# A change to a kernel

A Trainium2 kernel in raw Bass. Each change is traced through the code before it is run; then its result is given, and at the end why.

## The inputs

The reference program's inputs, by name, type and shape:

~~~text
x: float32 [128, 32, 128]
cond_1024: float32 [128, 128]
L0_cond_Wm: float32 [128, 768]
L0_cond_bm: float32 [768]
L0_cond_Lam_re: float32 [32]
L0_cond_Lam_im: float32 [32]
L0_cond_B_re: float32 [32, 128]
L0_cond_B_im: float32 [32, 128]
L0_cond_C_re: float32 [128, 32]
L0_cond_C_im: float32 [128, 32]
L0_cond_D_diag: float32 [128]
L0_cond_log_step: float32 [32]
L0_cond_Wc: float32 [128, 256]
L0_cond_bc: float32 [256]
L0_cond_W1: float32 [128, 512]
L0_cond_b1: float32 [512]
L0_cond_W2: float32 [512, 128]
L0_cond_b2: float32 [128]
~~~

## The kernel

This version passes the check below. Parts that the changes do not touch are left out, as marked.

~~~python
from contextlib import ExitStack
import numpy as np
import concourse.bass as bass
from concourse import mybir
ALU = mybir.AluOpType
ACT = mybir.ActivationFunctionType
F32 = mybir.dt.float32
F32R = mybir.dt.float32r
I32 = mybir.dt.int32
STEPS = 4
PAIRS = STEPS // 2
LAST_PARTS = [slice(j, j + 1) for j in range(STEPS)]
RING = 3
# ... lines 14 to 26 left out
def conditioned_s5_block(nc, x, cond, Wm, bm, Lam_re, Lam_im, B_re, B_im, C_re, C_im, D_diag,
                         log_step, Wc, bc, W1, b1, W2, b2, out):
    NB, L, D = x.shape
    P = Lam_re.shape[0]
    FF = W1.shape[1]
    NC = L // STEPS
    NF = FF // D
    CW = STEPS * D
    R = 2 * P
    assert NB == D == 128 and P == 32 and CW == PSUM_COLUMNS and NF * D == FF
    with ExitStack() as ctx:
        def sb(name, shape, dt=F32):
            return ctx.enter_context(nc.sbuf_tensor(name, shape, dt))
        def bank(name):
            return ctx.enter_context(nc.psum_tensor(name, [128, PSUM_COLUMNS], F32))
        def sem(name):
            return ctx.enter_context(nc.semaphore(name))
        cond_sb = sb("cond_sb", [NB, D])
        condT = sb("condT", [D, NB])
        wmod = sb("wmod", [D, 8 * D])
        rows = sb("rows", [128, 9 * D])
        ones = sb("ones", [128, 128])
        ident = sb("ident", [128, 128])
        same_part = sb("same_part", [128, R])
# ... lines 51 to 56 stand in the diff
        w1_sb = sb("w1_sb", [D, FF])
        w1_hi = sb("w1_hi", [D, FF], F32R)
        w1_lo = sb("w1_lo", [D, FF], F32R)
        w2_sb = sb("w2_sb", [D, NF, D])
        b2_rows = sb("b2_rows", [64, D])
# ... lines 62 to 65 left out
        shift1T = sb("shift1T", [D, NB])
        gate_a = sb("gate_a", [NB, D])
        gate_d = sb("gate_d", [NB, D])
        d_rows = sb("d_rows", [NB, D])
        d_col = sb("d_col", [D, 1])
        d_diag = sb("d_diag", [D, D])
        scale1 = sb("scale1", [NB, D])
        shift1 = sb("shift1", [NB, D])
# ... lines 74 to 78 left out
        shift_ff = sb("shift_ff", [NB, D])
        scale2 = sb("scale2", [NB, D])
        shift2a = sb("shift2a", [NB, D])
        shift2 = sb("shift2", [NB, D])
        gate_ff = sb("gate_ff", [NB, D])
        lam_rows = sb("lam_rows", [1, 3, 4, P])
# ... lines 85 to 91 stand in the diff
        lam_bar = sb("lam_bar", [128, 2, 2])
        re_sq, im_sq, re_im = (sb(name, [128, 1]) for name in ("re_sq", "im_sq", "re_im"))
        first_sine = sb("first_sine", [1, 1])
        first_gelu = sb("first_gelu", [1, 1])
# ... lines 96 to 111 stand in the diff
        x_shifted = sb("x_shifted", [NB, RING, CW])
        skip_part = sb("skip_part", [NB, RING, CW])
        skip = sb("skip", [NB, RING, CW])
        uT = sb("uT", [D, RING, STEPS, NB])
        z = sb("z", [2 * R, NC, PAIRS, NB])
# ... lines 117 to 123 left out
        h = sb("h", [D, 2, NF, CW])
        y2 = sb("y2", [NB, NC, CW])
        raw_stats = [sb(f"raw_stats{k}", [NB, NC, STEPS, 6]) for k in (1, 2)]
        mean_var = [sb(f"mean_var{k}", [NB, NC, STEPS, 2]) for k in (1, 2)]
        var_eps = [sb(f"var_eps{k}", [NB, NC, STEPS]) for k in (1, 2)]
        neg_mean = [sb(f"neg_mean{k}", [NB, NC, STEPS]) for k in (1, 2)]
        rstd = [sb(f"rstd{k}", [NB, NC, STEPS]) for k in (1, 2)]
        norm_bias = [sb(f"norm_bias{k}", [NB, NC, STEPS]) for k in (1, 2)]
        minus_half = sb("minus_half", [NB, STEPS])
        p_t1, p_t2 = bank("p_t1"), bank("p_t2")
# ... lines 134 to 136 left out
        p_h = [bank("p_h0"), bank("p_h1")]
        p_y = [bank("p_y0"), bank("p_y1")]
        last_banks = [p_y[(NC - 1) % 2], p_c, p_t1, p_b]
        x_landed = [sem(f"x_landed{c}") for c in range(NC)]
        log_step_landed, lam_landed, b_landed, c_landed = (sem("log_step_landed"), sem("lam_landed"), sem("b_landed"),
                                                           sem("c_landed"))
        cond_landed, wmod_a_landed, wmod_landed = sem("cond_landed"), sem("wmod_a_landed"), sem("wmod_landed")
        wc_landed, bm_landed, bc_landed, d_landed = sem("wc_landed"), sem("bm_landed"), sem("bc_landed"), sem("d_landed")
        w1_landed, w2_landed, b1_landed, b2_landed = (sem("w1_landed"), sem("w2_landed"), sem("b1_landed"),
                                                      sem("b2_landed"))
        const_chain, ident_ready = sem("const_chain"), sem("ident_ready")
        ones_ready, ones_r_ready, signs_ready = sem("ones_ready"), sem("ones_r_ready"), sem("signs_ready")
        rows_zeroed = sem("rows_zeroed")
# ... lines 150 to 156 stand in the diff
        bT_odd_zeroed, d_col_landed, d_diag_ready = sem("bT_odd_zeroed"), sem("d_col_landed"), sem("d_diag_ready")
        gate_a_ready, gate_ff_ready, skip_parts_ready = (sem("gate_a_ready"), sem("gate_ff_ready"),
                                                         sem("skip_parts_ready"))
        table_chain = sem("table_chain")
        cT_zeroed, cT_in_psum, cT_ready, b1_col_ready = (sem("cT_zeroed"), sem("cT_in_psum"), sem("cT_ready"),
                                                         sem("b1_col_ready"))
        condT_in_psum, condT_ready = sem("condT_in_psum"), sem("condT_ready")
        modT_in_psum, mod_a_in_psum = sem("modT_in_psum"), sem("mod_a_in_psum")
        mod_b_in_psum, mod_c_in_psum = sem("mod_b_in_psum"), sem("mod_c_in_psum")
        modT_ready, skip_tables_ready = sem("modT_ready"), sem("skip_tables_ready")
        modulation2_ready, ff_tables_ready = sem("modulation2_ready"), sem("ff_tables_ready")
        w1_hi_ready, w1_split = sem("w1_hi_ready"), sem("w1_split")
        b2_hi_ready, b2_split_ready = sem("b2_hi_ready"), sem("b2_split_ready")
        raw_ready, stats_ready = [sem("raw1_ready"), sem("raw2_ready")], [sem("stats1_ready"), sem("stats2_ready")]
# ... lines 171 to 183 left out
        even, odd = slice(0, R), slice(R, 2 * R)
        direct_norm2 = [*range(EARLY), NC - 1]
        def over_steps(table):
            return table[:, :].unsqueeze(1).to_broadcast([128, STEPS, 128])
        def by_parity(ap):
            return ap.rearrange("p (k e d) -> p e k d", e=2, k=PAIRS)
        def steps(ap):
            return ap.rearrange("p (s d) -> p s d", s=STEPS)
        block = ctx.enter_context(nc.Block())
        @block.sync
        def _(sp):
            def load_x(c):
                sp.dma_start(x_sb[:, c, :], x[:, c * STEPS:(c + 1) * STEPS, :].rearrange("b s d -> b (s d)")) \
                  .then_inc(x_landed[c], 16)
            def load_lam(source, k, landed):
                sp.dma_start(lam_rows[:, k, :, :], source.rearrange("(o g p) -> o g p", o=1, g=1)
                             .broadcast_to([1, 4, P])).then_inc(landed, 16)
            load_lam(log_step, 2, log_step_landed)
            load_lam(Lam_im, 1, lam_landed)
# ... lines 203 to 217 stand in the diff
            for row in (0, 32):
                sp.dma_start(b2_rows[row:row + 1, :], b2.rearrange("(o n) -> o n", o=1)).then_inc(b2_landed, 16)
            for c in range(3, NC):
                load_x(c)
            for c in range(NC - 1):
                sp.wait_ge(y2_ready, c + 1)
                sp.dma_start(out[:, c * STEPS:(c + 1) * STEPS, :].rearrange("b s d -> b (s d)"), y2[:, c, :]) \
                  .then_inc(stored, 16)
            for k, part in enumerate(LAST_PARTS):
                sp.wait_ge(y2_ready, NC + k)
                at = slice((NC - 1) * STEPS + part.start, (NC - 1) * STEPS + part.stop)
                sp.dma_start(out[:, at, :].rearrange("b s d -> b (s d)"),
                             y2[:, NC - 1, part.start * D:part.stop * D]).then_inc(stored, 16)
            sp.wait_ge(stored, 16 * (NC - 1 + len(LAST_PARTS)))
        @block.gpsimd
        def _(pool):
            count = {"const": 0}
            def const_link(ins):
                count["const"] += 1
                ins.then_inc(const_chain, 1)
                pool.wait_ge(const_chain, count["const"])
            def mark(table, offsets):
# ... lines 240 to 269 left out
            def scale_skip(c):
                s = c % RING
                pool.wait_ge(n1_ready, STEPS * (c + 1))
# ... lines 273 to 276 left out
            def add_skip(c):
# ... lines 278 to 282 left out
                pool.tensor_tensor(skip[:, s, :], skip_part[:, s, :], x_shifted[:, s, :], ALU.add) \
                    .then_inc(skip_ready, 1)
            def carry_matrices():
                def link(ins, count):
                    ins.then_inc(carry_chain, 1)
                    pool.wait_ge(carry_chain, count)
                by_row = [128, 2, R]
                re, im = lam_bar[:, 0, 0:1], lam_bar[:, 1, 0:1]
                pool.wait_ge(lam_bar_ready, 2)
                pool.tensor_tensor(re_sq[:, :], re, re, ALU.mult)
                pool.tensor_tensor(im_sq[:, :], im, im, ALU.mult)
# ... lines 294 to 300 stand in the diff
                                        lam_bar[:, 1, :].unsqueeze(2).to_broadcast(by_row), ALU.mult), 3)
                pool.tensor_tensor(carry[:, :, :], carry_part[:, :, :], carry_part2[:, :, :], ALU.add) \
                    .then_inc(carry_ready, 1)
            def second_scale():
                pool.wait_ge(ff_tables_ready, 1)
                pool.tensor_tensor(scale2[:, :], scale_c[:, :], scale_ff[:, :], ALU.mult).then_inc(modulation2_ready, 1)
            def second_shift():
                pool.tensor_tensor(shift2a[:, :], shift_c[:, :], scale_ff[:, :], ALU.mult).then_inc(table_chain, 1)
                pool.wait_ge(table_chain, 1)
                pool.tensor_tensor(shift2[:, :], shift_ff[:, :], shift2a[:, :], ALU.add).then_inc(modulation2_ready, 1)
            def shift_w(c):
# ... lines 312 to 314 left out
                pool.tensor_tensor(steps(w[:, c % RING, :]), steps(w_part[:, c % RING, :]), over_steps(shift2), ALU.add) \
                    .then_inc(w_ready, 1)
            def skip_tables():
                pool.wait_ge(skip_parts_ready, 1)
                pool.tensor_tensor(gate_d[:, :], gate_a[:, :], d_rows[:, :], ALU.mult).then_inc(table_chain, 1)
                pool.wait_ge(table_chain, 2)
                pool.tensor_tensor(skip_shift[:, :], shift1[:, :], gate_d[:, :], ALU.mult).then_inc(skip_tables_ready, 1)
                pool.tensor_tensor(skip_scale[:, :], scale1[:, :], gate_d[:, :], ALU.mult).then_inc(skip_tables_ready, 1)
            const_link(pool.memset(ident[:, :], 0.0))
            mark(ident, [0]).then_inc(ident_ready, 1)
# ... lines 325 to 329 left out
            pool.memset(bT_odd[:, 0, :], 0.0).then_inc(bT_odd_zeroed, 1)
# ... lines 331 to 335 left out
            ins = pool.tensor_tensor(other_all[:, :], other_all[:, :], minus_sign[:, :].to_broadcast([128, R]), ALU.mult)
            ins.then_inc(other_ready, 1)
            pool.wait_ge(other_ready, 1)
            pool.affine_select(out=other_part[:, :], in_=other_all[:, :], compare_op=ALU.is_ge, fill=0.0,
                               base=-R, pattern=[[0, R]], channel_multiplier=1)
            pool.dma_start(b1_rows[:, :], b1.rearrange("(f d) -> f d", f=NF)).then_inc(b1_landed, 16)
            pool.memset(cT_pair[:, :], 0.0).then_inc(cT_zeroed, 1)
# ... lines 343 to 377 left out
        def _(dve):
            count = {"chain": 0}
            def note(ins):
                count["chain"] += 1
                return ins.then_inc(chain, 1)
            def link(ins):
                note(ins)
                dve.wait_ge(chain, count["chain"])
            cells = iter(range(128))
            def cell(width=1):
                at = [next(cells) for _ in range(width)]
                return small[:, at[0]:at[-1] + 1]
            def raw_stats_of(k, c, js=range(STEPS)):
# ... lines 391 to 398 left out
                if js[-1] == STEPS - 1:
                    ins.then_inc(raw_ready[k], 1)
            def mean_var_of(k, c):
                dve.wait_ge(raw_ready[k], c + 1)
                for j in range(STEPS):
                    ins = dve.bn_aggr(mean_var[k][:, c, j, :], raw_stats[k][:, c, j, :])
                ins.then_inc(stats_ready[k], 1)
            dve.memset(ones[:, :], 1.0).then_inc(ones_ready, 1)
            dve.memset(rows[:, :], 0.0).then_inc(rows_zeroed, 1)
# ... lines 408 to 418 stand in the diff
            dve.wait_ge(lam_in_psum, 1)
            link(dve.tensor_copy(lam[:, 2:3], p_t1[:, 2:3]))
            lam_re, lam_im, log_dt = (lam[:, k:k + 1] for k in range(3))
            clamped, shifted, whole, f1, f, power = (cell() for _ in range(6))
            f2, f4, s4, s2, s1, f_power = cell(), cell(), cell(4), cell(2), cell(), cell()
            note(dve.tensor_scalar(shifted, log_dt, LOG2E, ROUND, ALU.mult, ALU.add))
            link(dve.tensor_scalar(clamped, log_dt, EXP_FLOOR, None, ALU.max))
            link(dve.tensor_scalar(whole, shifted, ROUND, -126.0, ALU.subtract, ALU.max))
            link(dve.scalar_tensor_tensor(f1, whole, -LN2_HI, clamped, ALU.mult, ALU.add))
            note(dve.scalar_tensor_tensor(f, whole, -LN2_LO, f1, ALU.mult, ALU.add))
            link(dve.tensor_scalar(power.bitcast(I32), whole, 127.0, 2.0 ** 23, ALU.add, ALU.mult))
            note(dve.tensor_tensor(f2, f, f, ALU.mult))
            link(dve.scalar_tensor_tensor(s4, series_odd[:, :], f, series_even[:, :], ALU.mult, ALU.add))
            note(dve.scalar_tensor_tensor(s2, s4[:, 1::2], f2, s4[:, 0::2], ALU.mult, ALU.add))
            note(dve.tensor_tensor(f4, f2, f2, ALU.mult))
            note(dve.tensor_tensor(f_power, f, power, ALU.mult))
            raw_stats_of(0, 0, [0])
            dve.wait_ge(chain, count["chain"])
            note(dve.scalar_tensor_tensor(s1, s2[:, 1:2], f4, s2[:, 0:1], ALU.mult, ALU.add))
            dve.wait_ge(lam_in_psum, 2)
            note(dve.tensor_copy(lam[:, 0:2], p_t2[:, 0:2]))
            dt, theta, decay_log, sq_im, norm2, inv_norm2 = (cell() for _ in range(6))
            raw_stats_of(0, 0, [1])
            dve.wait_ge(chain, count["chain"])
            note(dve.scalar_tensor_tensor(dt, s1, f_power, power, ALU.mult, ALU.add))
            raw_stats_of(0, 0, [2])
            dve.wait_ge(chain, count["chain"])
# ... lines 446 to 449 left out
            dve.wait_ge(chain, count["chain"])
            rounds_s, rounds, a1, a2, a3 = (cell() for _ in range(5))
            shifted, whole, f1, f, power, power_m1 = (cell() for _ in range(6))
            f2, f4, s4, s2, s1, f_power = cell(), cell(), cell(4), cell(2), cell(), cell()
            decay, decay_m1, ratio_re, ratio_im = (cell() for _ in range(4))
            note(dve.tensor_scalar(rounds_s, theta, float(1 / (2 * np.pi)), ROUND, ALU.mult, ALU.add))
            link(dve.tensor_scalar(shifted, decay_log, LOG2E, ROUND, ALU.mult, ALU.add))
            note(dve.tensor_scalar(rounds, rounds_s, ROUND, None, ALU.subtract))
            link(dve.tensor_scalar(whole, shifted, ROUND, None, ALU.subtract))
            mean_var_of(0, 0)
            note(dve.scalar_tensor_tensor(a1, rounds, -TWO_PI_HI, theta, ALU.mult, ALU.add))
            link(dve.scalar_tensor_tensor(f1, whole, -LN2_HI, decay_log, ALU.mult, ALU.add))
            note(dve.scalar_tensor_tensor(a2, rounds, -TWO_PI_MID, a1, ALU.mult, ALU.add))
            link(dve.scalar_tensor_tensor(f, whole, -LN2_LO, f1, ALU.mult, ALU.add))
            note(dve.scalar_tensor_tensor(a3, rounds, -TWO_PI_LO, a2, ALU.mult, ALU.add))
            link(dve.tensor_scalar(power.bitcast(I32), whole, 127.0, 2.0 ** 23, ALU.add, ALU.mult))
            note(dve.tensor_scalar(angles[:, 0:1], a3, -PI_BELOW, PI_BELOW, ALU.max, ALU.min))
            link(dve.scalar_tensor_tensor(s4, series_odd[:, :], f, series_even[:, :], ALU.mult, ALU.add))
            dve.tensor_scalar(angles[:, 1:2], angles[:, 0:1], 0.5, None, ALU.mult).then_inc(angles_ready, 1)
            note(dve.scalar_tensor_tensor(norm2, lam_re, lam_re, sq_im, ALU.mult, ALU.add))
            link(dve.tensor_tensor(f2, f, f, ALU.mult))
            note(dve.tensor_tensor(f4, f2, f2, ALU.mult))
            note(dve.scalar_tensor_tensor(s2, s4[:, 1::2], f2, s4[:, 0::2], ALU.mult, ALU.add))
            note(dve.tensor_tensor(f_power, f, power, ALU.mult))
# ... lines 474 to 486 stand in the diff
            dve.tensor_tensor(lam_bar_im, decay, sin, ALU.mult).then_inc(lam_bar_ready, 1)
            dve.wait_ge(chain, count["chain"])
# ... lines 489 to 506 stand in the diff
                   .then_inc(w1_split, 1)
            def split_b2():
                dve.wait_ge(b2_hi_ready, 1)
                dve.tensor_tensor(b2_split[32:33, :], b2_rows[32:33, :], b2_hi[32:33, :].bitcast(F32), ALU.subtract) \
                   .then_inc(b2_split_ready, 1)
            def scale_input(c):
                dve.wait_ge(n_in_psum, c + 1)
                if c == 0:
                    dve.wait_ge(modT_ready, 1)
                if c >= RING:
                    dve.wait_ge(b_done, PAIRS * (c - RING) + 1)
                dve.tensor_tensor(uT[:, c % RING, :, :], steps(p_t1[:, :]), over_steps(scale1T), ALU.mult) \
                   .then_inc(uT_ready, 1)
            def state(c, k):
                if c == 0 and k == 0:
                    dve.wait_ge(shift_state_ready, 1)
                dve.wait_ge(b_done, PAIRS * c + k + 1)
                inputs = p_t2 if c == 0 and k == 0 else p_b
                dve.tensor_tensor(z[:, c, k, :], inputs[:, k * NB:(k + 1) * NB], shift_state[:, :], ALU.add) \
                   .then_inc(z_ready, 1)
            def gate_state(c):
                dve.wait_ge(c_done, c + 1 if c < EARLY else 2 * (c + 1) - EARLY)
                if c == 0:
                    dve.wait_ge(gate_a_ready, 1)
                outputs = p_c if c < EARLY else p_split
                dve.tensor_tensor(steps(outputs), steps(outputs), over_steps(gate_a), ALU.mult).then_inc(gated_ready, 1)
            def add_state(c):
# ... lines 534 to 537 left out
                if c < EARLY:
                    dve.tensor_tensor(y1[:, c, :], p_c[:, :], skipped, ALU.add).then_inc(y1_ready, 1)
                else:
                    dve.tensor_tensor(by_parity(y1[:, c, :]), p_split.rearrange("p (e k d) -> p e k d", e=2, k=PAIRS),
                                      by_parity(skipped), ALU.add).then_inc(y1_ready, 1)
# ... lines 543 to 549 left out
            def scale_direct_w(c):
# ... lines 551 to 556 left out
                for j in range(STEPS):
                    at = slice(j * D, (j + 1) * D)
                    ins = dve.scalar_tensor_tensor(w_part[:, s, at], y1[:, c, at], mean_var[1][:, c, j, 0:1],
                                                   scale2[:, :], ALU.subtract, ALU.mult)
                ins.then_inc(w_part_ready, 1)
            def shift_direct_w(c):
# ... lines 563 to 567 left out
                for j in range(STEPS):
                    at = slice(j * D, (j + 1) * D)
                    ins = dve.scalar_tensor_tensor(w[:, s, at], w_part[:, s, at], rstd[1][:, c, j:j + 1],
                                                   shift2[:, :], ALU.mult, ALU.add)
                ins.then_inc(w_ready, 1)
            def low_v(c):
                s = c % RING
                if c >= RING:
                    dve.wait_ge(w1_done, NF * (c - RING + 1))
# ... lines 577 to 579 left out
            def add_ff(c):
# ... lines 581 to 585 left out
                dve.tensor_tensor(y2[:, c, :], ff_bank[:, :], y1[:, c, :], ALU.add).then_inc(y2_ready, 1)
            def add_last_ff():
                c = NC - 1
                for k, part in enumerate(LAST_PARTS):
                    at, ff_bank = slice(part.start * D, part.stop * D), last_banks[k]
                    by_step = [128, part.stop - part.start, D]
                    dve.wait_ge(w2_done, NC + k)
                    dve.tensor_tensor(ff_bank[:, at].rearrange("p (s d) -> p s d", d=D),
                                      ff_bank[:, at].rearrange("p (s d) -> p s d", d=D),
                                      gate_ff[:, :].unsqueeze(1).to_broadcast(by_step), ALU.mult) \
                       .then_inc(gated_ff_ready, 1)
                    dve.wait_ge(gated_ff_ready, NC + k)
                    dve.tensor_tensor(y2[:, c, at], ff_bank[:, at], y1[:, c, at], ALU.add).then_inc(y2_ready, 1)
            def raw1(c):
                raw_stats_of(0, c)
            def mean1(c):
                mean_var_of(0, c)
            def raw2(c):
                raw_stats_of(1, c)
            def mean2(c):
# ... lines 606 to 618 stand in the diff
            mean2(0)
            scale_input(1)
            scale_direct_w(0)
            shift_direct_w(0)
            state(1, 0)
# ... lines 624 to 629 stand in the diff
            add_state(1)
            raw2(1)
            mean2(1)
            state(2, 0)
            scale_direct_w(1)
            shift_direct_w(1)
            state(2, 1)
# ... lines 637 to 645 left out
            state(3, 0)
# ... lines 647 to 674 left out
        def _(act):
# ... lines 676 to 679 left out
            def norm1(c):
                if c >= 4:
                    act.wait_ge(n_in_psum, c - 3)
                    act.wait_ge(skip_part_ready, c - 3)
                act.wait_ge(rstd_ready[0], c + 1)
                for j in range(STEPS):
                    at = slice(j * D, (j + 1) * D)
                    nc.scalar.activation(n1[:, c % 4, at], x_sb[:, c, at], ACT.Identity,
                                         bias=norm_bias[0][:, c, j:j + 1], scale=rstd[0][:, c, j:j + 1]) \
                      .then_inc(n1_ready, 1)
            def norm2(c):
# ... lines 691 to 693 left out
                for j in range(STEPS):
                    at = slice(j * D, (j + 1) * D)
                    ins = nc.scalar.activation(n2[:, c % RING, at], y1[:, c, at], ACT.Identity,
                                               bias=norm_bias[1][:, c, j:j + 1], scale=rstd[1][:, c, j:j + 1])
                ins.then_inc(n2_ready, 1)
            def high_v(c):
                act.wait_ge(w_in_psum, c + 1)
                if c >= RING:
                    act.wait_ge(w1_done, NF * (c - RING + 1))
                into = v_first[:, :] if c == 0 else v_hi[:, c % RING, :]
                nc.scalar.copy(into, p_t2[:, :]).then_inc(v_hi_ready, 1)
            def gelu(f, c):
                if f == 0 and c >= 2:
                    act.wait_ge(w2_done, c - 1)
                act.wait_ge(w1_done, NF * c + f + 1)
                nc.scalar.activation(h[:, c % 2, f, :], p_h[f % 2][:, :], ACT.Gelu_apprx_tanh,
                                     bias=b1_col[:, f:f + 1]).then_inc(h_ready, 1)
            act.wait_ge(ones_ready, 1)
            nc.scalar.activation(first_sine[:, :], ones[0:1, 0:1], ACT.Sin)
            act.wait_ge(condT_in_psum, 1)
            nc.scalar.copy(condT[:, :], p_b[:, 0:NB]).then_inc(condT_ready, 1)
# ... lines 715 to 762 stand in the diff
            norm1(3)
            gelu(2, 0)
            gelu(3, 0)
# ... lines 766 to 776 stand in the diff
                gelu(2, i)
                gelu(3, i)
                if i + 1 < NC:
                    high_v(i + 1)
        @block.tensor
        def _(pe):
            def turn(dst, src, k):
                return pe.transpose(dst, src, ident[0:k, 0:k])
            def warm(free_bank, times):
                for _ in range(times):
                    pe.matmul(free_bank[:, 0:D], ident[:, :], ident[:, :], start=True, stop=True)
            def modulation(dst, first, width, bias_landed):
                pe.matmul(dst, condT[:, :], wmod[:, first:first + width], start=True, stop=False)
                pe.wait_ge(bias_landed, 16)
                return pe.matmul(dst, ones[:, :], rows[:, first:first + width], start=False, stop=True)
            def modulation_by_feature(dst, first):
                pe.matmul(dst, wmod[:, first:first + D], condT[:, :], start=True, stop=False)
                pe.wait_ge(bm_landed, 16)
                return pe.matmul(dst, rows[:, first:first + D], ones[:, :], start=False, stop=True)
            def turn_n(c):
                if c >= 1:
                    pe.wait_ge(uT_ready, c)
                for j in range(STEPS):
                    pe.wait_ge(n1_ready, STEPS * c + j + 1)
                    last = turn(p_t1[:, j * D:(j + 1) * D], n1[:, c % 4, j * D:(j + 1) * D], NB)
                last.then_inc(n_in_psum, 1)
            def turn_w(c):
# ... lines 804 to 808 left out
                for j in range(STEPS):
                    last = turn(p_t2[:, j * D:(j + 1) * D], w[:, c % RING, j * D:(j + 1) * D], NB)
                last.then_inc(w_in_psum, 1)
            def carry_state(c, k, before, state_before):
# ... lines 813 to 829 stand in the diff
                    pe.matmul(inputs[:, at], bT[:, :], by_pair[:, k, 0, :], start=True, stop=False)
                    last = pe.matmul(inputs[:, at], odd_table, by_pair[:, k, 1, :], start=False, stop=first)
                    if first:
                        last.then_inc(b_done, 1)
                    elif k == 0:
                        carry_state(c, 0, z[:, c - 1, PAIRS - 1, :], PAIRS * c)
                if c >= 1:
# ... lines 837 to 843 stand in the diff
                pe.wait_ge(z_ready, PAIRS * (c + 1))
                if c == 0:
                    pe.wait_ge(cT_ready, 1)
                else:
                    pe.wait_ge(y1_ready, c)
                for k in range(PAIRS):
                    if c < EARLY:
                        last = pe.matmul(p_c[:, 2 * k * D:2 * (k + 1) * D], z[:, c, k, :], cT_pair[:, :],
                                         start=False, stop=(k == PAIRS - 1))
                    else:
                        for e, rows in enumerate((even, odd)):
                            at = slice((2 * e + k) * D, (2 * e + k + 1) * D)
                            table = cT_pair[rows, e * D:(e + 1) * D]
                            last = pe.matmul(p_split[:, at], z[rows, c, k, :], table, start=True, stop=True)
                            if k == PAIRS - 1:
                                last.then_inc(c_done, 1)
                if c < EARLY:
                    last.then_inc(c_done, 1)
            def early_skip_shift(c):
                if c == 0:
                    pe.wait_ge(d_diag_ready, 1)
                    pe.wait_ge(modT_ready, 1)
                else:
                    pe.wait_ge(y1_ready, c)
                for j in range(STEPS):
                    pe.matmul(p_c[:, j * D:(j + 1) * D], shift1T[:, :], d_diag[:, :], start=(j == 0), stop=False)
            def early_skip(c, js):
                for j in js:
                    pe.matmul(p_c[:, j * D:(j + 1) * D], uT[:, c, j, :], d_diag[:, :], start=False, stop=False)
            def hidden(f, c):
                if f == 0:
                    pe.wait_ge(v_hi_ready, c + 1)
                    if c == 0:
                        pe.wait_ge(w1_landed, 16)
# ... lines 878 to 880 left out
                if NF * c + f >= 2:
                    pe.wait_ge(h_ready, NF * c + f - 1)
# ... lines 883 to 894 left out
                pe.matmul(p_h[f % 2][:, :], w1_hi[:, tile], lo, start=False, stop=True).then_inc(w1_done, 1)
            def ff_bias(c):
                def matmul(ff_bank, part):
                    width = part.stop - part.start
                    pe.matmul(ff_bank[:, part.start * D:part.stop * D].rearrange("p (s d) -> p s d", d=D), ones_r[:, :],
                              b2_split[:, :].unsqueeze(1).to_broadcast([128, width, D]), start=True, stop=False)
                if c == 0:
                    pe.wait_ge(b2_split_ready, 1)
                    pe.wait_ge(cT_ready, 1)
                elif c == 1:
                    pe.wait_ge(skip_parts_ready, 1)
# ... lines 906 to 909 left out
                else:
                    pe.wait_ge(y1_ready, NC)
                    pe.wait_ge(uT_ready, NC)
                    pe.wait_ge(z_ready, PAIRS * NC)
                    for ff_bank, part in zip(last_banks, LAST_PARTS):
                        matmul(ff_bank, part)
            def feed_forward(f, c, js=range(STEPS)):
                if f == 0 and c == 0:
                    pe.wait_ge(w2_landed, 16)
                pe.wait_ge(h_ready, NF * c + f + 1)
                for j in js:
                    ff_bank = last_banks[j] if c == NC - 1 else p_y[c % 2]
                    ends = f == NF - 1 and (c == NC - 1 or j == STEPS - 1)
# ... lines 923 to 926 left out
            pe.wait_ge(ident_ready, 1)
            warm(p_c, 4)
            pe.wait_ge(cond_landed, 16)
            turn(p_b[:, 0:NB], cond_sb[:, :], NB).then_inc(condT_in_psum, 1)
            pe.wait_ge(ones_ready, 1)
            pe.wait_ge(log_step_landed, 16)
            pe.matmul(p_t1[:, 2:3], lam_rows[:, 2, :, :].rearrange("o g p -> o (g p)"), ones[0:1, 0:1],
# ... lines 934 to 936 left out
            for k in range(2):
                last = pe.matmul(p_t2[:, k:k + 1], lam_rows[:, k, :, :].rearrange("o g p -> o (g p)"),
                                 ones[0:1, 0:1], start=True, stop=True)
            last.then_inc(lam_in_psum, 1)
            warm(p_c, 2)
            pe.wait_ge(condT_ready, 1)
# ... lines 943 to 976 stand in the diff
            early_skip_shift(1)
            warm(p_y[0], 4)
            state_inputs(1)
            early_skip(1, range(STEPS))
# ... lines 981 to 986 left out
            state_inputs(2)
# ... lines 988 to 1049 left out
~~~

## The check

Each version is built for the chip and then run in the instruction-level simulator with its race detector on. The run must end, and the outputs must be finite and agree with the reference within bounds. A version can fail by a data race, a semaphore race, a deadlock, NaN or inf, wrong values, a read of memory that it has not written, or a refusal by the build. The simulator fills memory that was never written with NaN and refuses most reads of bytes that still belong to an earlier tile.

## Change 1, to the kernel above

~~~diff
--- before.py
+++ after.py
@@ -51,6 +51,8 @@
         other_part = sb("other_part", [128, R])
         other_all = sb("other_all", [128, R])
         same_turned = sb("same_turned", [R, R])
+        same_q = sb("same_q", [R, 2, R])
+        other_q = sb("other_q", [R, 2, R])
         other_turned = sb("other_turned", [R, R])
         b1_rows = sb("b1_rows", [NF, D])
         b1_col = sb("b1_col", [D, NF])
@@ -85,7 +87,7 @@
         lam = sb("lam", [128, 3])
         series_even = sb("series_even", [128, 4])
         series_odd = sb("series_odd", [128, 4])
-        sign = sb("sign", [128, 1])
+        c_q = sb("c_q", [128, 2])
         minus_sign = sb("minus_sign", [128, 1])
         c_sign = sb("c_sign", [128, 1])
         small = sb("small", [128, 128])
@@ -96,16 +98,14 @@
         angles = sb("angles", [128, 2])
         sines = sb("sines", [128, 2])
         b_parts = sb("b_parts", [R, D])
-        b_swapped = sb("b_swapped", [R, D])
-        b_bar_part = sb("b_bar_part", [R, D])
-        b_bar = sb("b_bar", [R, D])
         bT = sb("bT", [D, 2 * R])
         bT_odd = sb("bT_odd", [D, 2, R])
         shift_state = sb("shift_state", [2 * R, NB])
         carry_part = sb("carry_part", [128, 2, R])
         carry_part2 = sb("carry_part2", [128, 2, R])
         carry = sb("carry", [128, 2, R])
-        c_parts = sb("c_parts", [D, 4, P])
+        c_parts = sb("c_parts", [D, 2, P])
+        cT = sb("cT", [R, D])
         cT_pair = sb("cT_pair", [2 * R, 2 * D])
         x_sb = sb("x_sb", [NB, NC, CW])
         n1 = sb("n1", [NB, 4, CW])
@@ -150,7 +150,9 @@
         chain = sem("chain")
         lam_in_psum = sem("lam_in_psum")
         angles_ready, sines_ready = sem("angles_ready"), sem("sines_ready")
-        b_bar_ready, bT_in_psum, bT_ready = sem("b_bar_ready"), sem("bT_in_psum"), sem("bT_ready")
+        bT_plain_in_psum, bT_in_psum, bT_ready = sem("bT_plain_in_psum"), sem("bT_in_psum"), sem("bT_ready")
+        cT_plain_in_psum, cT_plain_ready = sem("cT_plain_in_psum"), sem("cT_plain_ready")
+        q_ready, q_tables_ready = sem("q_ready"), sem("q_tables_ready")
         shift_state_in_psum, shift_state_ready = sem("shift_state_in_psum"), sem("shift_state_ready")
         lam_bar_ready, carry_chain, carry_ready = sem("lam_bar_ready"), sem("carry_chain"), sem("carry_ready")
         other_ready, turned_ready = sem("other_ready"), sem("turned_ready")
@@ -203,15 +205,12 @@
             load_lam(Lam_re, 0, lam_landed)
             load_x(0)
             sp.dma_start(wmod[:, 2 * D:6 * D], Wm[:, 2 * D:6 * D]).then_inc(wmod_landed, 16)
-            for table, upper, lower in ((b_swapped, B_im, B_re), (b_parts, B_re, B_im)):
-                sp.dma_start(table[0:P, :], upper).then_inc(b_landed, 16)
-                sp.dma_start(table[P:R, :], lower).then_inc(b_landed, 16)
+            sp.dma_start(b_parts[0:P, :], B_re).then_inc(b_landed, 16)
+            sp.dma_start(b_parts[P:R, :], B_im).then_inc(b_landed, 16)
             load_x(1)
             sp.dma_start(wmod[:, 6 * D:8 * D], Wc).then_inc(wc_landed, 16)
-            sp.dma_start(c_parts[:, 0::2, :], C_re.rearrange("d (o p) -> d o p", o=1).broadcast_to([D, 2, P])) \
-              .then_inc(c_landed, 16)
-            sp.dma_start(c_parts[:, 1::2, :], C_im.rearrange("d (o p) -> d o p", o=1).broadcast_to([D, 2, P])) \
-              .then_inc(c_landed, 16)
+            sp.dma_start(c_parts[:, 0, :], C_re).then_inc(c_landed, 16)
+            sp.dma_start(c_parts[:, 1, :], C_im).then_inc(c_landed, 16)
             load_x(2)
             sp.dma_start(w1_sb[:, :], W1).then_inc(w1_landed, 16)
             sp.dma_start(w2_sb[:, :, :], W2.rearrange("(f k) d -> k f d", k=D)).then_inc(w2_landed, 16)
@@ -294,7 +293,6 @@
                 link(pool.tensor_tensor(re_im[:, :], re, im, ALU.mult), 1)
                 pool.tensor_tensor(lam_bar[:, 0, 1:2], re_sq[:, :], im_sq[:, :], ALU.subtract)
                 link(pool.tensor_tensor(lam_bar[:, 1, 1:2], re_im[:, :], re_im[:, :], ALU.add), 2)
-                pool.wait_ge(b_bar_ready, 1)
                 pool.tensor_tensor(carry_part[:, :, :], same_part[:, :].unsqueeze(1).to_broadcast(by_row),
                                    lam_bar[:, 0, :].unsqueeze(2).to_broadcast(by_row), ALU.mult)
                 link(pool.tensor_tensor(carry_part2[:, :, :], other_part[:, :].unsqueeze(1).to_broadcast(by_row),
@@ -408,11 +406,9 @@
             for k in range(4):
                 dve.memset(series_even[:, k:k + 1], SERIES[2 * k])
                 dve.memset(series_odd[:, k:k + 1], SERIES[2 * k + 1])
-            dve.memset(sign[:, :], 1.0)
             dve.memset(minus_sign[:, :], -1.0)
             link(dve.memset(c_sign[:, :], -2.0))
             for at in (0, 2 * P):
-                dve.memset(sign[at:at + P, :], -1.0)
                 dve.memset(minus_sign[at:at + P, :], 1.0)
                 ins = dve.memset(c_sign[at:at + P, :], 2.0)
             ins.then_inc(signs_ready, 1)
@@ -474,13 +470,13 @@
             note(dve.tensor_scalar(power_m1, power, -1.0, None, ALU.add))
             link(dve.reciprocal(inv_norm2, norm2))
             note(dve.scalar_tensor_tensor(s1, s2[:, 1:2], f4, s2[:, 0:1], ALU.mult, ALU.add))
-            note(dve.tensor_tensor(ratio_re, lam_re, inv_norm2, ALU.mult))
-            link(dve.tensor_tensor(ratio_im, lam_im, inv_norm2, ALU.mult))
+            note(dve.scalar_tensor_tensor(ratio_re, lam_re, inv_norm2, c_sign[:, :], ALU.mult, ALU.mult))
+            link(dve.scalar_tensor_tensor(ratio_im, lam_im, inv_norm2, c_sign[:, :], ALU.mult, ALU.mult))
             note(dve.scalar_tensor_tensor(decay, s1, f_power, power, ALU.mult, ALU.add))
             link(dve.scalar_tensor_tensor(decay_m1, s1, f_power, power_m1, ALU.mult, ALU.add))
             sin, sin_half = sines[:, 0:1], sines[:, 1:2]
             half_sq, cos, cos_m1, num_re, t1, t2 = (cell() for _ in range(6))
-            q_re, minus_q_im, signed_q_im = (cell() for _ in range(3))
+            c_q_re, c_minus_q_im = c_q[:, 0:1], c_q[:, 1:2]
             lam_bar_re, lam_bar_im = lam_bar[:, 0, 0:1], lam_bar[:, 1, 0:1]
             dve.wait_ge(sines_ready, 1)
             note(dve.tensor_tensor(half_sq, sin_half, sin_half, ALU.mult))
@@ -489,18 +485,20 @@
             note(dve.tensor_scalar(cos, half_sq, -2.0, 1.0, ALU.mult, ALU.add))
             note(dve.tensor_scalar(cos_m1, half_sq, -2.0, None, ALU.mult))
             dve.wait_ge(lam_bar_ready, 1)
+            dve.wait_ge(other_ready, 1)
+            dve.tensor_scalar(other_turned[:, :], other_all[0:R, :], lam_bar_im[0:R, :], None, ALU.mult) \
+               .then_inc(turned_ready, 1)
+            dve.wait_ge(chain, count["chain"])
+            dve.tensor_tensor(lam_bar_re, decay, cos, ALU.mult).then_inc(lam_bar_ready, 1)
+            note(dve.scalar_tensor_tensor(num_re, decay_m1, cos, cos_m1, ALU.mult, ALU.add))
             note(dve.tensor_tensor(t1, lam_bar_im, ratio_im, ALU.mult))
             link(dve.tensor_tensor(t2, lam_bar_im, ratio_re, ALU.mult))
-            dve.tensor_tensor(lam_bar_re, decay, cos, ALU.mult).then_inc(lam_bar_ready, 1)
-            link(dve.scalar_tensor_tensor(num_re, decay_m1, cos, cos_m1, ALU.mult, ALU.add))
-            link(dve.scalar_tensor_tensor(minus_q_im, num_re, ratio_im, t2, ALU.mult, ALU.subtract))
-            note(dve.tensor_scalar(signed_q_im, minus_q_im, sign[:, :], None, ALU.mult))
-            note(dve.scalar_tensor_tensor(q_re, num_re, ratio_re, t1, ALU.mult, ALU.add))
-            dve.wait_ge(b_landed, 4 * 16)
-            dve.wait_ge(chain, count["chain"])
-            link(dve.tensor_scalar(b_bar_part[:, :], b_swapped[:, :], signed_q_im[0:R, :], None, ALU.mult))
-            dve.scalar_tensor_tensor(b_bar[:, :], b_parts[:, :], q_re[0:R, :], b_bar_part[:, :],
-                                     ALU.mult, ALU.subtract).then_inc(b_bar_ready, 1)
+            dve.wait_ge(lam_bar_ready, 2)
+            dve.wait_ge(ident_ready, 1)
+            dve.tensor_scalar(same_turned[:, :], ident[0:R, 0:R], lam_bar_re[0:R, :], None, ALU.mult) \
+               .then_inc(turned_ready, 1)
+            dve.scalar_tensor_tensor(c_minus_q_im, num_re, ratio_im, t2, ALU.mult, ALU.subtract).then_inc(q_ready, 1)
+            dve.scalar_tensor_tensor(c_q_re, num_re, ratio_re, t1, ALU.mult, ALU.add).then_inc(q_ready, 1)
             def low_w1():
                 dve.wait_ge(w1_hi_ready, 1)
                 dve.tensor_tensor(w1_lo[:, :], w1_sb[:, :], w1_hi[:, :].bitcast(F32), ALU.subtract) \
@@ -606,13 +604,12 @@
                 mean_var_of(1, c)
             scale_input(0)
             raw1(1)
+            state(0, 0)
             mean1(1)
-            state(0, 0)
             raw_stats_of(0, 2, [0, 1])
             state(0, 1)
             raw_stats_of(0, 2, [2, 3])
             mean1(2)
-            split_b2()
             gate_state(0)
             add_state(0)
             raw2(0)
@@ -624,6 +621,7 @@
             raw_stats_of(0, 3, [0, 1, 2])
             state(1, 1)
             scale_input(2)
+            split_b2()
             raw_stats_of(0, 3, [3])
             mean1(3)
             gate_state(1)
@@ -715,48 +713,53 @@
             act.wait_ge(modT_in_psum, 1)
             nc.scalar.copy(shift1T[:, :], p_y[0][:, 0:NB])
             nc.scalar.activation(scale1T[:, :], p_y[0][:, NB:2 * NB], ACT.Identity, bias=1.0).then_inc(modT_ready, 1)
+            act.wait_ge(bT_odd_zeroed, 1)
+            act.wait_ge(bT_plain_in_psum, 1)
+            nc.scalar.copy(bT_odd[:, 1, :], p_y[1][:, even]).then_inc(bT_ready, 1)
+            nc.scalar.copy(bT[:, even], p_y[1][:, even]).then_inc(bT_ready, 1)
+            act.wait_ge(mod_b_in_psum, 1)
+            nc.scalar.copy(gate_a[:, :], p_h[0][:, 0:D])
+            nc.scalar.copy(shift_ff[:, :], p_h[0][:, D:2 * D])
+            nc.scalar.copy(d_rows[:, :], p_h[0][:, 2 * D:3 * D]).then_inc(gate_a_ready, 1)
             act.wait_ge(angles_ready, 1)
             nc.scalar.activation(sines[:, :], angles[:, :], ACT.Sin).then_inc(sines_ready, 1)
             act.wait_ge(d_col_landed, 16)
             nc.scalar.activation(d_diag[:, :], ident[:, :], ACT.Identity, scale=d_col[:, :]).then_inc(d_diag_ready, 1)
+            act.wait_ge(cT_plain_in_psum, 1)
+            nc.scalar.copy(cT[:, :], p_y[0][0:R, 0:D]).then_inc(cT_plain_ready, 1)
             norm1(0)
-            act.wait_ge(lam_bar_ready, 2)
-            act.wait_ge(other_ready, 1)
-            nc.scalar.activation(other_turned[:, :], other_all[0:R, :], ACT.Identity, scale=lam_bar[0:R, 1, 0:1]) \
-              .then_inc(turned_ready, 1)
-            nc.scalar.activation(same_turned[:, :], ident[0:R, 0:R], ACT.Identity, scale=lam_bar[0:R, 0, 0:1]) \
-              .then_inc(turned_ready, 1)
-            act.wait_ge(mod_b_in_psum, 1)
-            nc.scalar.copy(gate_a[:, :], p_h[0][:, 0:D])
-            nc.scalar.copy(shift_ff[:, :], p_h[0][:, D:2 * D])
-            nc.scalar.copy(d_rows[:, :], p_h[0][:, 2 * D:3 * D]).then_inc(gate_a_ready, 1)
             act.wait_ge(mod_c_in_psum, 1)
             nc.scalar.activation(scale_ff[:, :], p_h[1][:, 0:D], ACT.Identity, bias=1.0)
             nc.scalar.activation(scale_c[:, :], p_h[1][:, 2 * D:3 * D], ACT.Identity, bias=1.0)
             nc.scalar.copy(shift_c[:, :], p_h[1][:, 3 * D:4 * D]).then_inc(ff_tables_ready, 1)
             act.wait_ge(bT_in_psum, 1)
-            nc.scalar.copy(bT_odd[:, 1, :], p_t2[:, even]).then_inc(bT_ready, 1)
-            nc.scalar.copy(bT[:, :], p_t2[:, 0:2 * R]).then_inc(bT_ready, 1)
+            nc.scalar.copy(bT[:, odd], p_y[1][:, odd]).then_inc(bT_ready, 1)
+            act.wait_ge(q_ready, 1)
+            nc.scalar.activation(other_q[:, :, :], other_all[0:R, :].unsqueeze(1).to_broadcast([R, 2, R]), ACT.Identity,
+                                 scale=c_q[0:R, 1:2]).then_inc(q_tables_ready, 1)
+            act.wait_ge(q_ready, 2)
+            nc.scalar.activation(same_q[:, :, :], ident[0:R, 0:R].unsqueeze(1).to_broadcast([R, 2, R]), ACT.Identity,
+                                 scale=c_q[0:R, 0:1]).then_inc(q_tables_ready, 1)
             act.wait_ge(shift_state_in_psum, 1)
             nc.scalar.copy(shift_state[:, :], p_h[0][:, 0:NB]).then_inc(shift_state_ready, 1)
+            nc.scalar.copy(b1_col[:, :], p_y[0][:, D:D + NF])
             act.wait_ge(cT_zeroed, 1)
             act.wait_ge(cT_in_psum, 1)
-            nc.scalar.activation(cT_pair[even, 0:D], p_y[0][even, 0:D], ACT.Identity, scale=c_sign[even, :])
-            nc.scalar.activation(cT_pair[odd, D:2 * D], p_y[0][odd, 0:D], ACT.Identity, scale=c_sign[odd, :])
-            nc.scalar.copy(b1_col[:, :], p_y[0][:, D:D + NF]).then_inc(cT_ready, 1)
+            nc.scalar.copy(cT_pair[even, 0:D], p_y[0][even, 2 * D:3 * D])
+            nc.scalar.copy(cT_pair[odd, D:2 * D], p_y[0][odd, 2 * D:3 * D]).then_inc(cT_ready, 1)
+            nc.scalar.activation(first_gelu[:, :], ones[0:1, 0:1], ACT.Gelu_apprx_tanh)
+            norm1(1)
             nc.scalar.copy(gate_ff[:, :], p_h[1][:, D:2 * D]).then_inc(gate_ff_ready, 1)
+            act.wait_ge(mod_a_in_psum, 1)
+            nc.scalar.copy(shift1[:, :], p_y[1][:, 0:D])
+            nc.scalar.activation(scale1[:, :], p_y[1][:, D:2 * D], ACT.Identity, bias=1.0).then_inc(skip_parts_ready, 1)
+            act.wait_ge(w1_landed, 16)
+            nc.scalar.copy(w1_hi[:, :], w1_sb[:, :]).then_inc(w1_hi_ready, 1)
+            norm1(2)
             act.wait_ge(b2_landed, 32)
             act.wait_ge(ones_r_ready, 1)
             nc.scalar.copy(b2_split[0:1, :], b2_rows[0:1, :])
             nc.scalar.copy(b2_hi[32:33, :], b2_rows[32:33, :]).then_inc(b2_hi_ready, 1)
-            norm1(1)
-            act.wait_ge(mod_a_in_psum, 1)
-            nc.scalar.copy(shift1[:, :], p_y[1][:, 0:D])
-            nc.scalar.activation(scale1[:, :], p_y[1][:, D:2 * D], ACT.Identity, bias=1.0).then_inc(skip_parts_ready, 1)
-            norm1(2)
-            act.wait_ge(w1_landed, 16)
-            nc.scalar.copy(w1_hi[:, :], w1_sb[:, :]).then_inc(w1_hi_ready, 1)
-            nc.scalar.activation(first_gelu[:, :], ones[0:1, 0:1], ACT.Gelu_apprx_tanh)
             high_v(0)
             gelu(0, 0)
             gelu(1, 0)
@@ -766,11 +769,11 @@
             high_v(1)
             for i in range(1, NC):
                 gelu(0, i)
-                if i == 1:
+                if i <= 2:
                     gelu(1, i)
                 if i + 1 < NC - 1:
                     norm2(i + 1)
-                if i >= 2:
+                if i >= 3:
                     gelu(1, i)
                 if i + 3 < NC:
                     norm1(i + 3)
@@ -813,17 +816,15 @@
                 pe.wait_ge(z_ready, state_before)
                 return pe.matmul(p_b[:, k * NB:(k + 1) * NB], carry[:, :, :].rearrange("r k p -> r (k p)"), before,
                                  start=False, stop=True)
-            def state_inputs(c):
+            def state_inputs(c, ks=range(PAIRS)):
                 pe.wait_ge(uT_ready, c + 1)
-                if c == 0:
-                    pe.wait_ge(bT_ready, 2)
-                else:
+                if c >= 1:
                     pe.wait_ge(z_ready, PAIRS * c)
                     if c > EARLY:
                         pe.wait_ge(y1_ready, c)
                 by_pair = uT[:, c % RING, :, :].rearrange("d (k e) b -> d k e b", e=2)
                 odd_table = bT_odd[:, :, :].rearrange("d k p -> d (k p)")
-                for k in range(PAIRS):
+                for k in ks:
                     at = slice(k * NB, (k + 1) * NB)
                     first = c == 0 and k == 0
                     inputs = p_t2 if first else p_b
@@ -837,7 +838,6 @@
                     last.then_inc(b_done, 1)
             def state_carried(c):
                 if c == 0:
-                    pe.wait_ge(bT_odd_zeroed, 1)
                     pe.wait_ge(carry_ready, 1)
                 carry_state(c, 1, z[:, c, 0, :], PAIRS * c + 1).then_inc(b_done, 1)
             def state_outputs(c):
@@ -943,34 +943,41 @@
             pe.wait_ge(wmod_a_landed, 16)
             modulation_by_feature(p_y[0][:, 0:NB], 0)
             modulation_by_feature(p_y[0][:, NB:2 * NB], D).then_inc(modT_in_psum, 1)
+            pe.wait_ge(b_landed, 2 * 16)
+            turn(p_y[1][:, even], b_parts[:, :], R).then_inc(bT_plain_in_psum, 1)
             pe.wait_ge(wmod_landed, 16)
             modulation(p_h[0][:, 0:2 * D], 2 * D, 2 * D, bm_landed)
             pe.wait_ge(d_landed, 16)
             pe.matmul(p_h[0][:, 2 * D:3 * D], ones[:, :], rows[:, 8 * D:9 * D], start=True, stop=True) \
               .then_inc(mod_b_in_psum, 1)
+            pe.wait_ge(modT_ready, 1)
+            pe.wait_ge(c_landed, 32)
+            turn(p_y[0][0:R, 0:D], c_parts[:, :, :].rearrange("d g p -> d (g p)"), D).then_inc(cT_plain_in_psum, 1)
             pe.wait_ge(wc_landed, 16)
             modulation(p_h[1][:, :], 4 * D, 4 * D, bc_landed).then_inc(mod_c_in_psum, 1)
+            pe.wait_ge(cT_plain_ready, 1)
+            pe.wait_ge(b1_landed, 16)
+            turn(p_y[0][:, D:D + NF], b1_rows[:, :], NF)
+            early_skip_shift(0)
             turn_n(0)
-            pe.wait_ge(modT_ready, 1)
-            pe.wait_ge(c_landed, 32)
-            turn(p_y[0][:, 0:D], c_parts[:, :, :].rearrange("d g p -> d (g p)"), D)
-            pe.wait_ge(b1_landed, 16)
-            turn(p_y[0][:, D:D + NF], b1_rows[:, :], NF).then_inc(cT_in_psum, 1)
-            early_skip_shift(0)
+            pe.wait_ge(bT_ready, 2)
             pe.wait_ge(turned_ready, 2)
-            pe.wait_ge(b_bar_ready, 1)
-            turn(p_t2[:, 0:R], b_bar[:, :], R)
-            pe.matmul(p_t2[:, R:2 * R], b_bar[:, :], same_turned[:, :], start=True, stop=False)
-            pe.matmul(p_t2[:, R:2 * R], b_bar[:, :], other_turned[:, :], start=False, stop=True).then_inc(bT_in_psum, 1)
-            pe.wait_ge(bT_ready, 2)
+            pe.matmul(p_y[1][:, odd], b_parts[:, :], other_turned[:, :], start=True, stop=False)
+            pe.matmul(p_y[1][:, odd], b_parts[:, :], same_turned[:, :], start=False, stop=True).then_inc(bT_in_psum, 1)
             pe.wait_ge(gate_a_ready, 1)
-            pe.matmul(p_h[0][:, 0:NB], bT[:, :], shift1T[:, :], start=True, stop=False)
-            pe.matmul(p_h[0][:, 0:NB], bT_odd[:, :, :].rearrange("d k p -> d (k p)"), shift1T[:, :], start=False,
-                      stop=True).then_inc(shift_state_in_psum, 1)
-            state_inputs(0)
-            early_skip(0, [0])
+            pe.matmul(p_h[0][:, 0:NB], bT_odd[:, :, :].rearrange("d k p -> d (k p)"), shift1T[:, :], start=True,
+                      stop=False)
+            pe.wait_ge(bT_ready, 3)
+            pe.matmul(p_h[0][:, 0:NB], bT[:, :], shift1T[:, :], start=False, stop=True).then_inc(shift_state_in_psum, 1)
+            state_inputs(0, [0])
+            pe.wait_ge(q_tables_ready, 2)
+            for start, table in ((True, other_q), (False, same_q)):
+                last = pe.matmul(p_y[0][:, 2 * D:3 * D], table[:, :, :].rearrange("k g p -> k (g p)"), cT[:, :],
+                                 start=start, stop=not start)
+            last.then_inc(cT_in_psum, 1)
+            state_inputs(0, [1])
             state_carried(0)
-            early_skip(0, [1, 2, 3])
+            early_skip(0, range(STEPS))
             state_outputs(0)
             modulation(p_y[1][:, 0:2 * D], 0, 2 * D, bm_landed).then_inc(mod_a_in_psum, 1)
             turn_n(1)
~~~

### Trace

1. Hunks in order.
   - New SBUF: `same_q`, `other_q` [64,2,64], `c_q` [128,2], `cT` [64,128]. `sign`, `b_swapped`, `b_bar_part` and `b_bar` go. `c_parts` shrinks to [128,2,32].
   - Semaphores: `b_bar_ready` goes. `bT_plain_in_psum`, `cT_plain_in_psum`, `cT_plain_ready`, `q_ready` and `q_tables_ready` come.
   - sp: two B loads and two C loads.
   - Pool: the wait on `b_bar_ready` goes.
   - DVE: `c_sign` enters the ratios, both turned tables move here, and q goes to `c_q`. `state(0, 0)` and `split_b2()` move.
   - ACT: B and C evacuations in two stages, q tables, `b1_col` apart from the `cT_pair` copies, reordered norms and copies, and `gelu(1, 2)` earlier.
   - PE: plain B in `p_y[1]` even columns, lambda·B in the odd ones; C, b1 and q·C in `p_y[0]`. `state_inputs(0)` is split, and waits move.

2. Does the algebra hold? B stays plain and C is multiplied by q. `c_sign` is 2 on rows 0-31 and -2 on rows 32-63. `other_all` has +1 at (k, k+32) and -1 at (k+32, k) after `minus_sign`. Row m < 32 gets 2·q_re·C_re from `same_q`. From `other_q` it gets (-1)(-2)(-q_im)·C_im = -2·q_im·C_im. Row m+32 gets -2·q_re·C_im and 2·(-q_im)·C_re. These are the scaled real and negated imaginary parts of C·q. For B, `other_turned` gives -lam_im·B_im and +lam_im·B_re, so the odd half is lambda·B. The values agree.

3. DVE chain. `decay`, `cos`, `cos_m1` and `decay_m1` are covered by `dve.wait_ge(chain, count["chain"])` before `lam_bar_re`. `num_re`, `t1` and `t2` all precede the wait inside `link(... t2 ...)`. `same_turned` reads `lam_bar_re` after `lam_bar_ready` 2. `other_turned` reads `other_all` after `other_ready` 1. `q_ready` counts two DVE writes: column 1 first, then column 0, and ACT reads column 1 at 1 and column 0 at 2. The Vector queue is strict FIFO, with one incrementing engine, so each count names its write.

4. Does `bT_odd` reach PE fully written once `state_carried` loses its wait? ACT executes `act.wait_ge(bT_odd_zeroed, 1)` before `bT_ready` 1, and PE waits `bT_ready` 2 before any use. That carries the Pool memset to PE. `bT[:, odd]` is covered by `bT_ready` 3. Removing `b_bar_ready` from Pool leaves `lam_bar_ready` 2, which covers both columns it reads.

5. Bank `p_y[1]`. The B transpose writes columns 0:64. ACT reads them twice, and PE waits `bT_ready` 2 before writing 64:128. ACT reads those, and `bT_ready` 3 comes before `modulation(p_y[1][:, 0:2 * D], ...)`. No engine overlaps another there.

6. Bank `p_y[0]`, first part. Feature modulation writes 0:256; ACT reads, and PE waits `modT_ready` 1. The C transpose writes rows 0-63, columns 0:128; ACT copies to `cT`, and PE waits `cT_plain_ready` 1. Then `turn(p_y[0][:, D:D + NF], b1_rows[:, :], NF)` writes from column 128, with no increment of its own. ACT reads it after `shift_state_in_psum`, an increment on a later matmul. The Trainium skill's TensorE page states that matmuls complete in program order, so `b1_col` reads finished data.

7. Is the bank free of PE while `b1_col` is copied? ACT order is: `other_q` (`q_tables_ready` 1), `same_q` (`q_tables_ready` 2), wait `shift_state_in_psum`, copy `shift_state`, then `nc.scalar.copy(b1_col[:, :], p_y[0][:, D:D + NF])`.
   PE order after `shift_state_in_psum` is: `state_inputs(0, [0])`, which waits `uT_ready` 1 and writes `p_t2`; `pe.wait_ge(q_tables_ready, 2)`; then two matmuls into `p_y[0][:, 2 * D:3 * D]`.
   The last ACT event known to PE is `same_q`, which comes before the `b1_col` copy. `uT_ready` 1 comes from DVE `scale_input(0)`, which waits only `n_in_psum` and `modT_ready`. `shift_state_ready` goes to `state(0, 0)`, whose `z_ready` PE awaits only later, in `state_carried(0)`. The `b1_col` copy itself has no increment; the first that covers it is `cT_ready`, awaited in `state_outputs(0)`, after the matmuls. No path orders the two.

8. Is this one bank and one quadrant? `p_y[0]` is 512 fp32 columns, 2 KiB, one bank. The copy reads 128 partitions. The matmul has a stationary table of 128 columns, so it writes 128 partitions too. The bytes are disjoint: columns from 128 against 256:384. The skill's PSUM page says a TensorE write and a ScalarE read in one bank and quadrant collide even at disjoint columns, and asks for semaphores by bank. Timing makes it real: at `q_tables_ready` 2, PE can start at once while ACT has one [128,128] copy before the `b1_col` read. Earlier, `b1_col` was read between `cT_in_psum` and `cT_ready`, with no PE write to this bank between them.

9. Could a later event save it? The `cT_pair` copies read `p_y[0]` after `cT_in_psum`, which is ordered. The first `p_y[0]` write after them, `warm(p_y[0], 4)`, follows the `cT_ready` wait. Only the `b1_col` pair stays open.

10. Deadlock in the start-up. ACT's `cT` copy precedes `norm1(0)` and needs only early PE work and `angles_ready`. PE's `turned_ready` needs `sines_ready`, which ACT gives before `norm1(0)`. `uT_ready` 1 needs `turn_n(0)`, already issued. `q_tables_ready` needs `q_ready`, which DVE gives before `scale_input(0)`. `state(0, 0)` needs `b_done` 1 and `shift_state_ready`, both reachable without `cT_in_psum`. No cycle appears. `split_b2()` now follows `scale_input(2)`; its hold on `ff_bias(0)` depends on PE lines left out, as does the earlier `gelu(1, 2)`.

11. Legality. The C transpose is [128,64] to [64,128] with a 128-wide identity. The zero-step inputs to ACT are SBUF reads with [64,1] scales. `cT_pair[odd, ...]` uses partitions 64:128 on both sides. The added SBUF is small and offset by removals. Nothing here is refused.

12. Weighing: algebra, chains and start-up waits close. The unordered ScalarE read and TensorE write in bank `p_y[0]` are the one open fault, met in the start-up before any output is stored. The forecast is a PSUM bank conflict, reported as a data race. The remaining doubt is whether the detector counts disjoint columns of a bank, and the unseen PE order.

Verdict before the run: it fails with a data race (chance of passing: 17 in 100).

### Result

The version failed with a data race.

~~~text
PsumBankConflict: PSUM bank conflict (core 0): PE WRITE(p_y0) and the earlier Activation READ(p_y0) both use PSUM bank 6, partitions 0-31, and nothing orders them: the earlier instruction is Activation instruction #27 and engine PE is only synchronized with Activation instructions through #25.
Prior Instruction I-847 : ACT TensorCopy out=[dt.float32@b1_col_set:[[4, 128], [1, 4]]] in=[dt.float32@p_y0_set+128:[[512, 128], [1, 4]]] 
Current Instruction I-1095 :  PE Matmult wait:S[q_tables_ready]>=2 out=[dt.float32@p_y0_set+256:[[512, 128], [1, 128]]] in=[dt.float32@cT_set:[[128, 64], [1, 128]], dt.float32@other_q_set:[[128, 64], [1, 128]]] start_tensor_calc=True stop_tensor_calc=False tile_size=(64, 128) tile_position=(0, 0) 
~~~

## Trying a fix

Steps 7 and 8 found this: Activation #27 (I-847) is the `b1_col` read of `p_y0`, PE matmul I-1095 writes bank 6, and `q_tables_ready` 2 orders PE only through #25. The read must precede that increment; `bT_in_psum` already covers the b1 transpose.

~~~diff
--- before.py
+++ after.py
@@ -735,4 +735,5 @@
             act.wait_ge(bT_in_psum, 1)
             nc.scalar.copy(bT[:, odd], p_y[1][:, odd]).then_inc(bT_ready, 1)
+            nc.scalar.copy(b1_col[:, :], p_y[0][:, D:D + NF])
             act.wait_ge(q_ready, 1)
             nc.scalar.activation(other_q[:, :, :], other_all[0:R, :].unsqueeze(1).to_broadcast([R, 2, R]), ACT.Identity,
@@ -743,5 +744,4 @@
             act.wait_ge(shift_state_in_psum, 1)
             nc.scalar.copy(shift_state[:, :], p_h[0][:, 0:NB]).then_inc(shift_state_ready, 1)
-            nc.scalar.copy(b1_col[:, :], p_y[0][:, D:D + NF])
             act.wait_ge(cT_zeroed, 1)
             act.wait_ge(cT_in_psum, 1)
~~~

The copy now sits between `bT_in_psum` 1, which follows the b1 transpose in PE order, and both `q_tables_ready` increments, which PE awaits before writing `p_y[0]` again. No count, wait or allocation changes, and no new cycle of waits arises. The remaining risk is a second fault hidden so far: the later `split_b2()` or the earlier `gelu(1, 2)` against PE lines left out. That risk looks small. Chance of passing: 88 in 100.

The patched version passed the check.

The run confirms that the moved read closes the reported conflict and that no further fault shows; the patched version was not run on a chip. The patch cures the fault and keeps the change. It gives up only the later place of the `b1_col` read, which now precedes the q tables. "must precede that increment" is too strong: an increment on the copy, awaited by PE before the q·C matmuls, would also do.

## Why change 1 failed

What decides is the unit of collision, bank × quadrant, which the Trainium skill's PSUM page gives. In the first kernel the `b1_col` read sat between `cT_in_psum` and `cT_ready`, with no PE write to `p_y[0]` in between.

A chip can be harmed when the two overlap: `PSUM_COLLISION` and likely a wrong `b1_col` (not run).

The trace in hindsight. The forecast was right. Steps 7 and 8 decided it: the last ACT event PE knows is `same_q`, and disjoint columns still share a bank. The message settles the doubt whether the detector counts disjoint columns.

Step 10 is false in one clause: the `cT` copy "needs only early PE work and `angles_ready`". Before it ACT also waits `rows_zeroed` 1, `ones_ready` 1, `bT_odd_zeroed` 1 and `d_col_landed` 16. None of them makes a cycle, as the patched version keeps all four.

Step 2's entries of `other_all` rest on left-out lines. Step 10 left `split_b2()` and `gelu(1, 2)` open; the patched version keeps both unchanged, so they pass the check. No second fault was named.

To carry over. When a new matmul goes into a PSUM bank whose other columns another engine still has to evacuate, check that the semaphore value PE awaits is raised by the last such read or by a later compute instruction or explicit drain of its engine, directly or through a chain of waits, or that the read itself waits for the new matmul, counting by bank and quadrant. Do this above all when that read has no increment of its own.
